# A change to a kernel

A Trainium2 kernel in raw Bass. Each change is traced through the code before it is run; then its result is given, and at the end why.

## The inputs

The reference program's inputs, by name, type and shape:

~~~text
x: float32 [64, 64, 256]
cond_1024: float32 [64, 256]
L0_cond_W_q: float32 [256, 256]
L0_cond_b_q: float32 [256]
L0_cond_W_kv: float32 [256, 512]
L0_cond_b_kv: float32 [512]
L0_cond_no_op_k: float32 [1, 16, 1, 16]
L0_cond_no_op_v: float32 [1, 16, 1, 16]
L0_cond_W_proj: float32 [256, 256]
L0_cond_b_proj: float32 [256]
L1_cond_W_z: float32 [256, 256]
L1_cond_U_z: float32 [256, 256]
L1_cond_C_z: float32 [256, 256]
L1_cond_b_z: float32 [256]
L1_cond_W_r: float32 [256, 256]
L1_cond_U_r: float32 [256, 256]
L1_cond_C_r: float32 [256, 256]
L1_cond_b_r: float32 [256]
L1_cond_W: float32 [256, 256]
L1_cond_U: float32 [256, 256]
L1_cond_C: float32 [256, 256]
L1_cond_b: float32 [256]
~~~

## The kernel

This version passes the check below.

~~~python
from contextlib import ExitStack
import concourse.bass as bass
from concourse import mybir
F32 = mybir.dt.float32
F32R = mybir.dt.float32r
F16 = mybir.dt.float16
I32 = mybir.dt.int32
BF16 = mybir.dt.bfloat16
ALU = mybir.AluOpType
ACT = mybir.ActivationFunctionType
P = 128
HEADS = 16
HALF = 8
GB = 8
TS = 16
GS = 4
BQ, NK, NV, BKV, BP, BZ, BR, BC = 0, 2, 4, 6, 10, 12, 14, 16
BIAS_ROWS = 18
H_SCALE = 2.0 ** 10
U_TOP = 2.0 ** 14
Z, R, C = 0, 1, 2
def build(nc, x, cond, consts, W_q, b_q, W_kv, b_kv, no_op_k, no_op_v, W_proj, b_proj,
          W_z, U_z, C_z, b_z, W_r, U_r, C_r, b_r, W, U, C_, b, out):
    B, T, D = x.shape
    KC = D // P
    G = B // GB
    SLICES = T // TS
    PAIRS = TS // 2
    HD = D // HEADS
    assert B == 64 and KC == 2 and HD * HALF == P and GB * HEADS == P and G == 8
    with ExitStack() as ctx:
        def sb(name, shape, dt=F32):
            return ctx.enter_context(nc.sbuf_tensor(name, shape, dt))
        def sem(name):
            return ctx.enter_context(nc.semaphore(name))
        ps = ctx.enter_context(nc.psum_tensor("ps", [P, 8, 512], F32))
        cst = sb("cst", [P, P + HALF + GB])
        ident = cst[:, 0:P]
        head_mask = cst[:, P:P + HALF]
        batch_mask = cst[:, P + HALF:]
        bias_rows = sb("bias_rows", [BIAS_ROWS, P])
        cond_sb = sb("cond_sb", [B, D])
        wq = sb("wq", [P, KC, D])
        wkv = sb("wkv", [P, KC, 2 * D])
        wp = sb("wp", [P, KC, D])
        w_in = [sb(f"w_in{g}", [P, KC, D]) for g in range(3)]
        w_rec = [sb(f"w_rec{g}", [P, KC, D]) for g in range(3)]
        w_hi = [sb(f"w_hi{g}", [P, KC, D], F32R) for g in range(3)]
        w_lo = [sb(f"w_lo{g}", [P, KC, D], F32R) for g in range(3)]
        u_part = [[sb(f"u{g}_{n}", [P, KC, D], F16) for n in range(2)] for g in range(3)]
        w_cond = [sb(f"w_cond{g}", [P, KC, D]) for g in range(3)]
        xn = sb("xn", [P, 2, PAIRS, D])
        bias = sb("bias", [P, BIAS_ROWS])
        condT = sb("condT", [P, KC, B])
        wqT = sb("wqT", [P, 2, D])
        kv_off = sb("kv_off", [P, 4])
        dkv = sb("dkv", [P, 4, B])
        blk = sb("blk", [P, 4, B, HALF])
        dq = sb("dq", [P, KC, G, 2, GB * HALF])
        s_off = sb("s_off", [P, G])
        nproj = sb("nproj", [P, G, D])
        x_off = sb("x_off", [P, KC])
        vcond = sb("vcond", [P, 3, KC, B])
        zeros = sb("zeros", [P, 512], BF16)
        xT = sb("xT", [P, KC, T, B])
        x_hi = sb("x_hi", [P, KC, T, B], F32R)
        x_lo = sb("x_lo", [P, KC, T, B], F32R)
        w1 = sb("w1", [P, G, TS * GB])
        w1m = sb("w1m", [P, G, TS * GB])
        hs = sb("hs", [P, 2, KC, B])
        h16 = [sb(f"h16_{n}", [P, KC, B], F16) for n in range(2)]
        r_g = sb("r_g", [P, KC, B])
        z_g = sb("z_g", [P, KC, B])
        c_g = sb("c_g", [P, KC, B])
        rh = sb("rh", [P, KC, B])
        rh16 = [sb(f"rh16_{n}", [P, KC, B], F16) for n in range(2)]
        u_max = sb("u_max", [P, 3])
        u_top = sb("u_top", [P, 3])
        u_pow = sb("u_pow", [P, 3])
        u_scale = sb("u_scale", [P, 3])
        scale = sb("scale", [P, 3])
        unscale = sb("unscale", [P, 3])
        keep = sb("keep", [P, KC, B])
        zc = sb("zc", [P, KC, B])
        y = sb("y", [P, 2, KC, 2, B])
        small_in = sem("small_in")
        bias_in = sem("bias_in")
        attn_in = sem("attn_in")
        x_in = [sem(f"x_in{s}") for s in range(SLICES)]
        gru_in = sem("gru_in")
        out_done = sem("out_done")
        pe_prep = sem("pe_prep")
        act_prep = sem("act_prep")
        dve_prep = sem("dve_prep")
        turn_ready = sem("turn_ready")
        xT_act = sem("xT_act")
        xT_dve = sem("xT_dve")
        score_ready = sem("score_ready")
        w1_ready = sem("w1_ready")
        w1m_ready = sem("w1m_ready")
        attn_ready = sem("attn_ready")
        x1_ready = sem("x1_ready")
        clean = sem("clean")
        v_ready = sem("v_ready")
        seeded = [sem("seeded_z"), sem("seeded_r"), sem("seeded_c")]
        hs_ready = [sem(f"hs_ready{k}") for k in range(KC)]
        h16_ready = [[sem(f"h16_{n}_ready{k}") for k in range(KC)] for n in range(2)]
        r_pre = [sem(f"r_pre{k}") for k in range(KC)]
        z_pre = [sem(f"z_pre{k}") for k in range(KC)]
        c_pre = [sem(f"c_pre{k}") for k in range(KC)]
        r_ready = [sem(f"r_ready{k}") for k in range(KC)]
        z_ready = sem("z_ready")
        c_ready = [sem(f"c_ready{k}") for k in range(KC)]
        rh_ready = [sem(f"rh_ready{k}") for k in range(KC)]
        rh16_ready = [[sem(f"rh16_{n}_ready{k}") for k in range(KC)] for n in range(2)]
        projected = sem("projected")
        u_max_ready = sem("u_max_ready")
        u_top_ready = sem("u_top_ready")
        scale_ready = sem("scale_ready")
        x_hi_ready = sem("x_hi_ready")
        x_lo_ready = sem("x_lo_ready")
        split = sem("split")
        w_split = sem("w_split")
        zc_ready = [sem(f"zc_ready{k}") for k in range(KC)]
        y_ready = sem("y_ready")
        yT_ready = sem("yT_ready")
        o_ready = sem("o_ready")
        GATE_BANK = {R: 0, Z: 2, C: 4}
        YT_BANK = 6
        GROUPS = T // GS
        assert GROUPS % 2 == 0 and GROUPS >= 4
        def gate(g, m, par, v, n=1):
            at = (par * GS + v) * B
            return ps[:, GATE_BANK[g] + m, at:at + n * B]
        def gate_both(g, par, v, n=1):
            at = (par * GS + v) * B
            return ps[:, GATE_BANK[g]:GATE_BANK[g] + KC, at:at + n * B]
        def pair_of(p):
            return xT[:, :, bass.ds(2 * p, 2), :].rearrange("p k t b -> p k (t b)")
        def value(eng, v):
            return v if isinstance(v, int) else eng.snap(v)
        def groups(eng, body):
            body(0, 0, first=True)
            with eng.Fori(0, GROUPS // 2 - 1) as i:
                body(2 * i + 1, 1)
                body(2 * i + 2, 0)
            body(GROUPS - 1, 1, last=True)
        block = ctx.enter_context(nc.Block())
        @block.sync
        def _(sp):
            sp.dma_start(cst[:], consts).then_inc(small_in, 16)
            sp.dma_start(cond_sb[:], cond).then_inc(small_in, 16)
            for s in range(SLICES):
                if s >= 2:
                    sp.wait_ge(turn_ready, 4 * (s - 1))
                for q in range(2):
                    src = x[:, s * TS:(s + 1) * TS, :].rearrange("b (i q) d -> q b i d", q=2)[q]
                    sp.dma_start(xn[q * B:(q + 1) * B, s % 2], src).then_inc(x_in[s], 16)
            with sp.Fori(0, T // 2) as pair:
                sp.wait_ge(o_ready, pair + 1)
                for q in range(2):
                    dst = out.rearrange("b (i q) (k e) -> q b i k e", q=2, k=KC)[q][:, bass.ds(pair, 1)]
                    src = pair_of(pair)[q * B:(q + 1) * B]
                    sp.dma_start(dst.rearrange("b i k e -> b (i k) e"), src).then_inc(out_done, 16)
            sp.wait_ge(out_done, 16 * T)
        @block.tensor
        def _(pe):
            mm = nc.tensor.matmul
            pe.wait_ge(small_in, 16 * 2)
            for k in range(KC):
                nc.tensor.transpose(ps[:, 0, k * B:(k + 1) * B], cond_sb[:, k * P:(k + 1) * P], ident[0:B, 0:B])
            pe.wait_ge(bias_in, 16 * 8)
            nc.tensor.transpose(ps[:, 0, 256:256 + BIAS_ROWS], bias_rows[:],
                                ident[0:BIAS_ROWS, 0:BIAS_ROWS]).then_inc(pe_prep, 1)
            pe.wait_ge(attn_in, 16 * 3)
            for j in range(2):
                for k in range(KC):
                    i = nc.tensor.transpose(ps[:, 1, j * D + k * P:j * D + (k + 1) * P],
                                            wq[:, k, j * P:(j + 1) * P], ident)
            i.then_inc(pe_prep, 1)
            pe.wait_ge(dve_prep, 1)
            for o in range(4):
                for k in range(KC):
                    i = mm(ps[:, 2, o * B:(o + 1) * B], wkv[:, k, o * P:(o + 1) * P], condT[:, k, :],
                           start=(k == 0), stop=(k == KC - 1))
            i.then_inc(pe_prep, 1)
            pe.wait_ge(dve_prep, 2)
            for m in range(KC):
                for j in range(2):
                    mm(ps[:, 3, m:m + 1], wp[:, j, m * P:(m + 1) * P], bias[:, NV + j:NV + j + 1],
                       start=(j == 0), stop=(j == 1))
            pe.wait_ge(dve_prep, 5)
            for g in range(G):
                for j in range(2):
                    i = mm(ps[j * 64:(j + 1) * 64, 3, 8 + g:9 + g], blk[:, j, g * GB:(g + 1) * GB, :],
                           bias[:, BQ + j:BQ + j + 1], start=True, stop=True)
            i.then_inc(pe_prep, 1)
            pe.wait_ge(act_prep, 1)
            for k in range(KC):
                for j in range(2):
                    mm(ps[:, 4 + 2 * k + j, :], wqT[:, j, k * P:(k + 1) * P], blk[:, j],
                       start=True, stop=True).then_inc(pe_prep, 1)
            pe.wait_ge(dve_prep, 6)
            for g in range(G):
                if g == 2:
                    pe.wait_ge(act_prep, 1)
                if g == 4:
                    pe.wait_ge(dve_prep, 7)
                for j in range(2):
                    i = mm(ps[j * 64:(j + 1) * 64, g // 2, (g % 2) * D:(g % 2 + 1) * D],
                           blk[:, 2 + j, g * GB:(g + 1) * GB, :], wp[:, j, :], start=True, stop=True)
                if g % 2:
                    i.then_inc(pe_prep, 1)
            def turn(s):
                pe.wait_ge(x_in[s], 32)
                for q in range(4):
                    if q == 0 and s == 0:
                        pe.wait_ge(act_prep, 4)
                        pe.wait_ge(dve_prep, 10)
                    elif q % 2 == 0:
                        pe.wait_ge(xT_act, 2 * s + q // 2)
                    elif 2 * s + q // 2:
                        pe.wait_ge(xT_dve, 2 * s + q // 2)
                    for k in range(KC):
                        for p in range(2):
                            i = nc.tensor.transpose(
                                ps[:, q % 2, k * 256 + p * P:k * 256 + (p + 1) * P],
                                xn[:, s % 2, 2 * q + p, k * P:(k + 1) * P], ident)
                    i.then_inc(turn_ready, 1)
            turn(0)
            for s in range(SLICES):
                pe.wait_ge(xT_act, 2 * s + 2)
                pe.wait_ge(xT_dve, 2 * s + 2)
                if s:
                    pe.wait_ge(w1_ready, G * s)
                for g in range(G):
                    for k in range(KC):
                        i = mm(ps[:, 2 + g // 4, (g % 4) * P:(g % 4 + 1) * P], dq[:, k, g],
                               xT[:, k, s * TS:(s + 1) * TS, g * GB:(g + 1) * GB],
                               start=(k == 0), stop=(k == KC - 1))
                    if g % 4 == 3:
                        i.then_inc(score_ready, 1)
                if s < SLICES - 1:
                    turn(s + 1)
                for gh in range(2):
                    pe.wait_ge(w1m_ready, 2 * s + gh + 1)
                    for m in range(KC):
                        if gh == 0 and m == 0 and s:
                            pe.wait_ge(x1_ready, 4 * s)
                        bank = ps[:, 4 + gh * 2 + m].rearrange("p (t c) -> p t c", c=4 * GB)
                        for gl in range(4):
                            i = mm(bank[:, :, gl * GB:(gl + 1) * GB],
                                   nproj[:, gh * 4 + gl, m * P:(m + 1) * P], w1m[:, gh * 4 + gl],
                                   start=True, stop=True)
                        i.then_inc(attn_ready, 1)
            pe.wait_ge(gru_in, 16 * 9)
            pe.wait_ge(x1_ready, 4 * SLICES)
            for g in range(3):
                for m in range(KC):
                    for k in range(KC):
                        i = mm(ps[:, 7, (g * KC + m) * B:(g * KC + m + 1) * B],
                               w_cond[g][:, k, m * P:(m + 1) * P], condT[:, k, :],
                               start=(k == 0), stop=(k == KC - 1))
            i.then_inc(pe_prep, 1)
            for bank in range(6):
                i = mm(ps[:, bank, :], zeros[:, 0:P], zeros[:], start=True, stop=True)
            i.then_inc(clean, 1)
            def add(dst, lhsT, rhs):
                return mm(dst, lhsT, rhs, start=False, stop=False, skip_group_check=True)
            PASSES = [(m, k, n) for m in range(KC) for k in range(KC) for n in range(3)]
            def project(g, which, grp, par):
                for m, k, n in PASSES[which]:
                    w, xp = ((w_hi, x_hi), (w_lo, x_hi), (w_hi, x_lo))[n]
                    i = add(gate(g, m, par, 0, GS), w[g][:, k, m * P:(m + 1) * P],
                        xp[:, k, bass.ds(grp * GS, GS), :].rearrange("p t b -> p (t b)"))
                if g == C and which.stop == len(PASSES):
                    i.then_inc(projected, 1)
            def recur(g, par, v, n, parts, ready, one_more, done=None):
                for k in range(KC):
                    pe.wait_ge(ready[n][k], one_more)
                    for w in range(2 - n):
                        for m in range(KC):
                            i = add(gate(g, m, par, v), u_part[g][w][:, k, m * P:(m + 1) * P], parts[n][:, k])
                            if done and k == KC - 1:
                                i.then_inc(done[m], 1)
            WHILE_RH = [None, slice(2, 3), slice(5, 6), slice(8, 10)]
            WHILE_H = [((R, slice(0, 6)), (C, slice(0, 2))),
                       ((R, slice(6, 12)), (C, slice(3, 5))),
                       ((Z, slice(0, 6)), (C, slice(6, 8))),
                       ((Z, slice(6, 12)), (C, slice(10, 12)))]
            def group(grp, par, first=False, last=False):
                for v in range(GS):
                    one_more = value(pe, GS * grp + v + 1)
                    recur(R, par, v, 0, h16, h16_ready, one_more)
                    if v == 1 and not last:
                        pe.wait_ge(seeded[Z], grp + 2)
                    recur(Z, par, v, 0, h16, h16_ready, one_more)
                    recur(R, par, v, 1, h16, h16_ready, one_more, r_pre)
                    recur(Z, par, v, 1, h16, h16_ready, one_more, z_pre)
                    if not (first and v < 2):
                        pair = 2 * grp + v // 2 - 1
                        if v % 2 == 0:
                            pe.wait_ge(y_ready, 2 * pair + 2)
                            if not first:
                                pe.wait_ge(o_ready, pair)
                        i = nc.tensor.transpose(ps[:, YT_BANK, (v % 2) * P:(v % 2 + 1) * P],
                                                y[:, (v // 2 + 1) % 2, v % 2].rearrange("p t b -> p (t b)"), ident)
                        if v % 2:
                            i.then_inc(yT_ready, 1)
                    if WHILE_RH[v] and not last:
                        project(C, WHILE_RH[v], grp + 1, 1 - par)
                    recur(C, par, v, 0, rh16, rh16_ready, one_more)
                    recur(C, par, v, 1, rh16, rh16_ready, one_more, c_pre)
                    if not last:
                        for g, which in WHILE_H[v]:
                            if v == 0:
                                pe.wait_ge(seeded[g], grp + 2)
                            if g == Z:
                                pe.wait_ge(z_ready, one_more)
                            if g == C:
                                pe.wait_ge(c_ready[PASSES[which][-1][0]], one_more)
                            project(g, which, grp + 1, 1 - par)
            pe.wait_ge(x_lo_ready, 4 * SLICES)
            pe.wait_ge(w_split, 6)
            for g in (R, Z, C):
                pe.wait_ge(seeded[g], 1)
                project(g, slice(0, len(PASSES)), 0, 0)
            groups(pe, group)
            pe.wait_ge(y_ready, T)
            pe.wait_ge(o_ready, T // 2 - 1)
            for k in range(KC):
                i = nc.tensor.transpose(ps[:, YT_BANK, k * P:(k + 1) * P],
                                        y[:, 1, k].rearrange("p t b -> p (t b)"), ident)
            i.then_inc(yT_ready, 1)
        @block.scalar
        def _(act):
            for src, dst in ((W_kv, wkv), (W_q, wq), (W_proj, wp)):
                act.dma_start(dst[:], src.rearrange("(k p) n -> p k n", p=P)).then_inc(attn_in, 16)
            for src, dst in ((U_z, w_rec[Z]), (W_r, w_in[R]), (U_r, w_rec[R]), (W, w_in[C]), (U, w_rec[C]),
                             (W_z, w_in[Z]), (C_r, w_cond[R]), (C_z, w_cond[Z]), (C_, w_cond[C])):
                act.dma_start(dst[:], src.rearrange("(k p) n -> p k n", p=P)).then_inc(gru_in, 16)
            act.wait_ge(pe_prep, 2)
            nc.scalar.copy(wqT[:].rearrange("p j c -> p (j c)"), ps[:, 1, :]).then_inc(act_prep, 1)
            act.wait_ge(pe_prep, 6)
            nc.scalar.copy(dq[:, 0, :, 0, :], ps[:, 4].rearrange("p (g n) -> p g n", g=G))
            nc.scalar.copy(dq[:, 0, :, 1, :], ps[:, 5].rearrange("p (g n) -> p g n", g=G)).then_inc(act_prep, 1)
            for n in range(2):
                act.wait_ge(pe_prep, 9 + n)
                nc.scalar.copy(nproj[:, 2 * n:2 * n + 2, :].rearrange("p g e -> p (g e)"),
                               ps[:, n, :]).then_inc(act_prep, 1)
            def turned(s, which=(0, 2)):
                for q in which:
                    act.wait_ge(turn_ready, 4 * s + q + 1)
                    nc.scalar.copy(
                        xT[:, :, bass.ds(s * TS + 4 * q, 4), :].rearrange("p k t b -> p k (t b)"),
                        ps[:, 0].rearrange("p (k n) -> p k n", k=KC)).then_inc(xT_act, 1)
            def softmax(s, gh):
                for g in range(4 * gh, 4 * gh + 4):
                    if g % 4 == 0:
                        act.wait_ge(score_ready, 2 * s + g // 4 + 1)
                    nc.scalar.activation(w1[:, g], ps[:, 2 + g // 4, (g % 4) * P:(g % 4 + 1) * P],
                                         ACT.Sigmoid, bias=s_off[:, g:g + 1]).then_inc(w1_ready, 1)
            def round_x1(s):
                for gh in range(2):
                    for m in range(KC):
                        act.wait_ge(x1_ready, 4 * s + 2 * gh + m + 1)
                        cols = slice(4 * GB * gh, 4 * GB * (gh + 1))
                        nc.scalar.copy(x_hi[:, m, bass.ds(s * TS, TS), cols],
                                       xT[:, m, bass.ds(s * TS, TS), cols]).then_inc(x_hi_ready, 1)
            act.wait_ge(dve_prep, 7)
            turned(0)
            with act.Fori(0, SLICES - 1) as s:
                softmax(s, 0)
                turned(s + 1, (0,))
                softmax(s, 1)
                turned(s + 1, (2,))
                round_x1(s)
            softmax(SLICES - 1, 0)
            softmax(SLICES - 1, 1)
            round_x1(SLICES - 1)
            def seed(g, par):
                nc.scalar.copy(
                    gate_both(g, par, 0, GS).rearrange("p k (t b) -> p k t b", t=GS),
                    vcond[:, g].rearrange("p k (u b) -> p k u b", u=1).broadcast_to([P, KC, GS, B])
                ).then_inc(seeded[g], 1)
            act.wait_ge(v_ready, 2)
            act.wait_ge(clean, 1)
            for g in (R, Z, C):
                seed(g, 0)
            def copy_pair(pair):
                act.wait_ge(yT_ready, pair + 1)
                nc.scalar.copy(pair_of(pair), ps[:, YT_BANK, 0:D].rearrange("p (k e) -> p k e", k=KC)
                               ).then_inc(o_ready, 1)
            def group(grp, par, first=False, last=False):
                for v in range(GS):
                    one_more = value(act, GS * grp + v + 1)
                    if v == 0 and not last:
                        act.wait_ge(projected, grp + 1)
                        seed(C, 1 - par)
                    for m in range(KC):
                        act.wait_ge(r_pre[m], one_more)
                        nc.scalar.activation(r_g[:, m], gate(R, m, par, v), ACT.Sigmoid,
                                             scale=unscale[:, R:R + 1]).then_inc(r_ready[m], 1)
                    if v == 0 and not last:
                        seed(R, 1 - par)
                    act.wait_ge(z_pre[KC - 1], one_more)
                    nc.scalar.activation(z_g[:], gate_both(Z, par, v), ACT.Sigmoid,
                                         scale=unscale[:, Z:Z + 1]).then_inc(z_ready, 1)
                    for m in range(KC):
                        act.wait_ge(c_pre[m], one_more)
                        nc.scalar.activation(c_g[:, m], gate(C, m, par, v), ACT.Tanh,
                                             scale=unscale[:, C:C + 1]).then_inc(c_ready[m], 1)
                    if v == 0 and not last:
                        seed(Z, 1 - par)
                    if v % 2 and not (first and v < 2):
                        copy_pair(2 * grp + v // 2 - 1)
            groups(act, group)
            copy_pair(T // 2 - 1)
        @block.vector
        def _(dve):
            def per_column(v, n):
                return v.rearrange("p (c u) -> p c u", u=1).broadcast_to([P, v.shape[1], n])
            nc.vector.memset(zeros[:], 0.0)
            dve.wait_ge(pe_prep, 1)
            nc.vector.tensor_copy(condT[:].rearrange("p k b -> p (k b)"),
                                  ps[:, 0, 0:KC * B]).then_inc(dve_prep, 1)
            nc.vector.tensor_copy(bias[:], ps[:, 0, 256:256 + BIAS_ROWS]).then_inc(dve_prep, 1)
            dve.wait_ge(dve_prep, 2)
            nc.vector.tensor_tensor(kv_off[:], bias[:, BKV:BKV + 4], bias[:, NK:NK + 4],
                                    ALU.subtract).then_inc(dve_prep, 1)
            dve.wait_ge(dve_prep, 3)
            dve.wait_ge(pe_prep, 3)
            nc.vector.tensor_tensor(dkv[:], ps[:, 2, 0:4 * B].rearrange("p (o b) -> p o b", o=4),
                                    per_column(kv_off[:], B), ALU.add).then_inc(dve_prep, 1)
            dve.wait_ge(dve_prep, 4)
            for first in (0, 2):
                for o in (first, first + 1):
                    i = nc.vector.tensor_tensor(
                        blk[:, o], per_column(dkv[:, o], HALF),
                        head_mask.rearrange("p (u h) -> p u h", u=1).broadcast_to([P, B, HALF]), ALU.mult)
                i.then_inc(dve_prep, 1)
            dve.wait_ge(gru_in, 16 * 9)
            for g in range(3):
                nc.vector.tensor_reduce(u_max[:, g:g + 1], w_rec[g][:].rearrange("p k n -> p (k n)"),
                                        mybir.AxisListType.X, ALU.max,
                                        apply_absolute_value=True).then_inc(u_max_ready, 1)
            dve.wait_ge(pe_prep, 4)
            nc.vector.tensor_copy(s_off[:], ps[:, 3, 8:8 + G])
            nc.vector.tensor_tensor(x_off[:], ps[:, 3, 0:KC], bias[:, BP:BP + KC],
                                    ALU.add).then_inc(dve_prep, 1)
            dve.wait_ge(pe_prep, 8)
            for j in range(2):
                i = nc.vector.tensor_copy(dq[:, 1, :, j, :], ps[:, 6 + j].rearrange("p (g n) -> p g n", g=G))
            i.then_inc(dve_prep, 1)
            for n in range(2):
                dve.wait_ge(pe_prep, 11 + n)
                nc.vector.tensor_copy(nproj[:, 4 + 2 * n:6 + 2 * n, :].rearrange("p g e -> p (g e)"),
                                      ps[:, 2 + n, :]).then_inc(dve_prep, 1)
            dve.wait_ge(u_top_ready, 1)
            nc.vector.tensor_scalar(u_pow[:].bitcast(I32), u_top[:].bitcast(I32), 0x7F800000, None,
                                    ALU.bitwise_and).then_inc(scale_ready, 1)
            dve.wait_ge(scale_ready, 1)
            nc.vector.tensor_scalar(unscale[:], u_pow[:], 2.0 ** -40, 1 / (U_TOP * H_SCALE),
                                    ALU.max, ALU.mult).then_inc(scale_ready, 1)
            dve.wait_ge(scale_ready, 2)
            nc.vector.reciprocal(scale[:], unscale[:]).then_inc(scale_ready, 1)
            dve.wait_ge(scale_ready, 3)
            nc.vector.tensor_scalar(u_scale[:], scale[:], 1 / H_SCALE, None, ALU.mult).then_inc(scale_ready, 1)
            dve.wait_ge(dve_prep, 10)
            def turned(s, q):
                dve.wait_ge(turn_ready, 4 * s + q + 1)
                nc.vector.tensor_copy(
                    xT[:, :, bass.ds(s * TS + 4 * q, 4), :].rearrange("p k t b -> p k (t b)"),
                    ps[:, 1].rearrange("p (k n) -> p k n", k=KC)).then_inc(xT_dve, 1)
            def mask(s, gh):
                dve.wait_ge(w1_ready, G * s + 4 * gh + 4)
                nc.vector.tensor_tensor(
                    w1m[:, 4 * gh:4 * gh + 4].rearrange("p g (t b) -> p (g t) b", b=GB),
                    w1[:, 4 * gh:4 * gh + 4].rearrange("p g (t b) -> p (g t) b", b=GB),
                    batch_mask.rearrange("p (u b) -> p u b", u=1).broadcast_to([P, 4 * TS, GB]),
                    ALU.mult).then_inc(w1m_ready, 1)
            def block_of(s, gh, m):
                return slice(None), m, bass.ds(s * TS, TS), slice(4 * GB * gh, 4 * GB * (gh + 1))
            def residual(s):
                for gh in range(2):
                    for m in range(KC):
                        dve.wait_ge(attn_ready, 4 * s + 2 * gh + m + 1)
                        cols = xT[block_of(s, gh, m)]
                        nc.vector.scalar_tensor_tensor(
                            out=cols, in0=ps[:, 4 + 2 * gh + m].rearrange("p (t c) -> p t c", t=TS),
                            scalar=x_off[:, m:m + 1], in1=cols,
                            op0=ALU.add, op1=ALU.add).then_inc(x1_ready, 1)
                for gh in range(2):
                    for m in range(KC):
                        dve.wait_ge(x_hi_ready, 4 * s + 2 * gh + m + 1)
                        at = block_of(s, gh, m)
                        nc.vector.tensor_tensor(x_lo[at], xT[at], x_hi[at].bitcast(F32),
                                                ALU.subtract).then_inc(x_lo_ready, 1)
            for q in (1, 3):
                turned(0, q)
            with dve.Fori(0, SLICES - 1) as s:
                for gh in range(2):
                    turned(s + 1, 2 * gh + 1)
                    mask(s, gh)
                residual(s)
            for gh in range(2):
                mask(SLICES - 1, gh)
            residual(SLICES - 1)
            dve.wait_ge(pe_prep, 13)
            nc.vector.tensor_tensor(
                vcond[:].rearrange("p g k b -> p (g k) b"),
                ps[:, 7, 0:6 * B].rearrange("p (o b) -> p o b", o=6),
                per_column(bias[:, BZ:BZ + 6], B), ALU.add).then_inc(v_ready, 1)
            dve.wait_ge(v_ready, 1)
            for g in range(3):
                i = nc.vector.tensor_scalar(vcond[:, g], vcond[:, g], scale[:, g:g + 1], None, ALU.mult)
            i.then_inc(v_ready, 1)
            for k in range(KC):
                nc.vector.memset(hs[:, 1, k], 0.0).then_inc(hs_ready[k], 1)
                for n in range(2):
                    nc.vector.memset(h16[n][:, k], 0.0).then_inc(h16_ready[n][k], 1)
            def in_parts(whole, a, b, op, whole_ready, parts, parts_ready, count):
                for k in range(KC):
                    if a is zc:
                        dve.wait_ge(zc_ready[k], count - 1)
                    else:
                        dve.wait_ge(r_ready[k], count)
                    nc.vector.tensor_tensor(parts[0][:, k], a[:, k], b[:, k], op).then_inc(parts_ready[0][k], 1)
                for k in range(KC):
                    nc.vector.tensor_tensor(whole[:, k], a[:, k], b[:, k], op).then_inc(whole_ready[k], 1)
                for k in range(KC):
                    dve.wait_ge(whole_ready[k], count)
                    nc.vector.tensor_tensor(parts[1][:, k], whole[:, k], parts[0][:, k],
                                            ALU.subtract).then_inc(parts_ready[1][k], 1)
            def group(grp, par, first=False, last=False):
                for v in range(GS):
                    t = GS * grp + v
                    one_more, two_more = value(dve, t + 1), value(dve, t + 2)
                    now, prev = hs[:, v % 2], hs[:, (v + 1) % 2]
                    in_parts(rh, r_g, prev, ALU.mult, rh_ready, rh16, rh16_ready, one_more)
                    dve.wait_ge(z_ready, one_more)
                    nc.vector.scalar_tensor_tensor(out=keep[:], in0=z_g[:], scalar=1.0, in1=prev,
                                                   op0=ALU.subtract, op1=ALU.mult)
                    for k in range(KC):
                        dve.wait_ge(c_ready[k], one_more)
                        nc.vector.scalar_tensor_tensor(out=zc[:, k], in0=z_g[:, k], scalar=H_SCALE, in1=c_g[:, k],
                                                       op0=ALU.mult, op1=ALU.mult).then_inc(zc_ready[k], 1)
                    in_parts(now, zc, keep, ALU.subtract, hs_ready, h16, h16_ready, two_more)
                    slot = v // 2
                    if v % 2 == 0 and not first:
                        dve.wait_ge(yT_ready, 2 * grp + slot - 1)
                    nc.vector.scalar_tensor_tensor(
                        out=y[:, slot, :, v % 2], in0=now, scalar=1 / H_SCALE,
                        in1=xT[:, :, bass.ds(t, 1), :].rearrange("p k t b -> p k (t b)"),
                        op0=ALU.mult, op1=ALU.add).then_inc(y_ready, 1)
            groups(dve, group)
        @block.gpsimd
        def _(pool):
            tt, copy = nc.gpsimd.tensor_tensor, nc.gpsimd.tensor_copy
            done = [0]
            def after(i):
                i.then_inc(split, 1)
                done[0] += 1
                pool.wait_ge(split, done[0])
            for src, at, n in ((b_q, BQ, 2), (no_op_k, NK, 2), (no_op_v, NV, 2), (b_kv, BKV, 4),
                               (b_proj, BP, 2), (b_z, BZ, 2), (b_r, BR, 2), (b, BC, 2)):
                pool.dma_start(bias_rows[at:at + n, :], src).then_inc(bias_in, 16)
            pool.wait_ge(u_max_ready, 3)
            nc.gpsimd.partition_all_reduce(u_top[:], u_max[:], P, bass.bass_isa.ReduceOp.max
                                           ).then_inc(u_top_ready, 1)
            pool.wait_ge(scale_ready, 4)
            for g in range(3):
                for whole, by, hi, lo in ((w_in[g], scale, w_hi[g][:], w_lo[g][:]),
                                          (w_rec[g], u_scale, u_part[g][0][:], u_part[g][1][:])):
                    after(nc.gpsimd.tensor_scalar(whole[:], whole[:], by[:, g:g + 1], None, ALU.mult))
                    after(copy(hi, whole[:]))
                    tt(lo, whole[:], hi.bitcast(F32) if whole is w_in[g] else hi, ALU.subtract).then_inc(w_split, 1)
_INS = ["x", "cond_1024", "L0_cond_W_q", "L0_cond_b_q", "L0_cond_W_kv", "L0_cond_b_kv",
        "L0_cond_no_op_k", "L0_cond_no_op_v", "L0_cond_W_proj", "L0_cond_b_proj",
        "L1_cond_W_z", "L1_cond_U_z", "L1_cond_C_z", "L1_cond_b_z",
        "L1_cond_W_r", "L1_cond_U_r", "L1_cond_C_r", "L1_cond_b_r",
        "L1_cond_W", "L1_cond_U", "L1_cond_C", "L1_cond_b"]
_ROWS = {"b_q", "b_kv", "no_op_k", "no_op_v", "b_proj", "b_z", "b_r", "b"}
def kernel(**inputs):
    import numpy as np
    import concourse.bacc as bacc
    from concourse.bass_utils import run_bass_kernel_spmd
    nc = bacc.Bacc("TRN2", target_bir_lowering=False, num_devices=1)
    arrays, args = {}, []
    def give(name, a):
        a = np.ascontiguousarray(a)
        arrays[name] = a
        return nc.dram_tensor(name, a.shape, mybir.dt.from_np(a.dtype), kind="ExternalInput").ap()
    p = np.arange(P)
    consts = np.concatenate([np.eye(P), p[:, None] // 16 == np.arange(HALF),
                             p[:, None] // HALF % GB == np.arange(GB)], axis=1).astype(np.float32)
    for name in _INS:
        a = np.asarray(inputs[name])
        if name.split("cond_", 1)[-1] in _ROWS:
            a = a.reshape(-1, P)
        args.append(give("in_" + name, a))
        if name == "cond_1024":
            args.append(give("in_consts", consts))
    shape = np.asarray(inputs["x"]).shape
    args.append(nc.dram_tensor("out_0", shape, F32, kind="ExternalOutput").ap())
    build(nc, *args)
    r = run_bass_kernel_spmd(nc, [arrays], core_ids=[0])
    return r.results[0]["out_0"]
~~~

## The check

Each version is built for the chip and then run in the instruction-level simulator with its race detector on. The run must end, and the outputs must be finite and agree with the reference within bounds. A version can fail by a data race, a semaphore race, a deadlock, NaN or inf, wrong values, a read of memory that it has not written, or a refusal by the build. The simulator fills memory that was never written with NaN and refuses most reads of bytes that still belong to an earlier tile.

## Change 1, to the kernel above

~~~diff
--- before.py
+++ after.py
@@ -47,7 +47,8 @@
         w_rec = [sb(f"w_rec{g}", [P, KC, D]) for g in range(3)]
         w_hi = [sb(f"w_hi{g}", [P, KC, D], F32R) for g in range(3)]
         w_lo = [sb(f"w_lo{g}", [P, KC, D], F32R) for g in range(3)]
-        u_part = [[sb(f"u{g}_{n}", [P, KC, D], F16) for n in range(2)] for g in range(3)]
+        u_part = {g: [sb(f"u{g}_{n}", [P, KC, D], F16 if g == Z else BF16) for n in range(2 if g == Z else 3)]
+                  for g in (Z, R, C)}
         w_cond = [sb(f"w_cond{g}", [P, KC, D]) for g in range(3)]
         xn = sb("xn", [P, 2, PAIRS, D])
         bias = sb("bias", [P, BIAS_ROWS])
@@ -74,12 +75,12 @@
         c_g = sb("c_g", [P, KC, B])
         rh = sb("rh", [P, KC, B])
         rh16 = [sb(f"rh16_{n}", [P, KC, B], F16) for n in range(2)]
-        u_max = sb("u_max", [P, 3])
-        u_top = sb("u_top", [P, 3])
-        u_pow = sb("u_pow", [P, 3])
-        u_scale = sb("u_scale", [P, 3])
-        scale = sb("scale", [P, 3])
-        unscale = sb("unscale", [P, 3])
+        u_max = sb("u_max", [P, 1])
+        u_top = sb("u_top", [P, 1])
+        u_pow = sb("u_pow", [P, 1])
+        u_scale = sb("u_scale", [P, 1])
+        scale = sb("scale", [P, 1])
+        unscale = sb("unscale", [P, 1])
         keep = sb("keep", [P, KC, B])
         zc = sb("zc", [P, KC, B])
         y = sb("y", [P, 2, KC, 2, B])
@@ -278,7 +279,7 @@
             def recur(g, par, v, n, parts, ready, one_more, done=None):
                 for k in range(KC):
                     pe.wait_ge(ready[n][k], one_more)
-                    for w in range(2 - n):
+                    for w in range(len(u_part[g]) - n):
                         for m in range(KC):
                             i = add(gate(g, m, par, v), u_part[g][w][:, k, m * P:(m + 1) * P], parts[n][:, k])
                             if done and k == KC - 1:
@@ -400,16 +401,16 @@
                     for m in range(KC):
                         act.wait_ge(r_pre[m], one_more)
                         nc.scalar.activation(r_g[:, m], gate(R, m, par, v), ACT.Sigmoid,
-                                             scale=unscale[:, R:R + 1]).then_inc(r_ready[m], 1)
+                                             scale=1 / H_SCALE).then_inc(r_ready[m], 1)
                     if v == 0 and not last:
                         seed(R, 1 - par)
                     act.wait_ge(z_pre[KC - 1], one_more)
                     nc.scalar.activation(z_g[:], gate_both(Z, par, v), ACT.Sigmoid,
-                                         scale=unscale[:, Z:Z + 1]).then_inc(z_ready, 1)
+                                         scale=unscale[:, 0:1]).then_inc(z_ready, 1)
                     for m in range(KC):
                         act.wait_ge(c_pre[m], one_more)
                         nc.scalar.activation(c_g[:, m], gate(C, m, par, v), ACT.Tanh,
-                                             scale=unscale[:, C:C + 1]).then_inc(c_ready[m], 1)
+                                             scale=1 / H_SCALE).then_inc(c_ready[m], 1)
                     if v == 0 and not last:
                         seed(Z, 1 - par)
                     if v % 2 and not (first and v < 2):
@@ -440,10 +441,8 @@
                         head_mask.rearrange("p (u h) -> p u h", u=1).broadcast_to([P, B, HALF]), ALU.mult)
                 i.then_inc(dve_prep, 1)
             dve.wait_ge(gru_in, 16 * 9)
-            for g in range(3):
-                nc.vector.tensor_reduce(u_max[:, g:g + 1], w_rec[g][:].rearrange("p k n -> p (k n)"),
-                                        mybir.AxisListType.X, ALU.max,
-                                        apply_absolute_value=True).then_inc(u_max_ready, 1)
+            nc.vector.tensor_reduce(u_max[:], w_rec[Z][:].rearrange("p k n -> p (k n)"), mybir.AxisListType.X,
+                                    ALU.max, apply_absolute_value=True).then_inc(u_max_ready, 1)
             dve.wait_ge(pe_prep, 4)
             nc.vector.tensor_copy(s_off[:], ps[:, 3, 8:8 + G])
             nc.vector.tensor_tensor(x_off[:], ps[:, 3, 0:KC], bias[:, BP:BP + KC],
@@ -513,7 +512,8 @@
                 per_column(bias[:, BZ:BZ + 6], B), ALU.add).then_inc(v_ready, 1)
             dve.wait_ge(v_ready, 1)
             for g in range(3):
-                i = nc.vector.tensor_scalar(vcond[:, g], vcond[:, g], scale[:, g:g + 1], None, ALU.mult)
+                i = nc.vector.tensor_scalar(vcond[:, g], vcond[:, g],
+                                            scale[:, 0:1] if g == Z else H_SCALE, None, ALU.mult)
             i.then_inc(v_ready, 1)
             for k in range(KC):
                 nc.vector.memset(hs[:, 1, k], 0.0).then_inc(hs_ready[k], 1)
@@ -565,16 +565,25 @@
             for src, at, n in ((b_q, BQ, 2), (no_op_k, NK, 2), (no_op_v, NV, 2), (b_kv, BKV, 4),
                                (b_proj, BP, 2), (b_z, BZ, 2), (b_r, BR, 2), (b, BC, 2)):
                 pool.dma_start(bias_rows[at:at + n, :], src).then_inc(bias_in, 16)
-            pool.wait_ge(u_max_ready, 3)
+            pool.wait_ge(u_max_ready, 1)
             nc.gpsimd.partition_all_reduce(u_top[:], u_max[:], P, bass.bass_isa.ReduceOp.max
                                            ).then_inc(u_top_ready, 1)
-            pool.wait_ge(scale_ready, 4)
-            for g in range(3):
-                for whole, by, hi, lo in ((w_in[g], scale, w_hi[g][:], w_lo[g][:]),
-                                          (w_rec[g], u_scale, u_part[g][0][:], u_part[g][1][:])):
-                    after(nc.gpsimd.tensor_scalar(whole[:], whole[:], by[:, g:g + 1], None, ALU.mult))
-                    after(copy(hi, whole[:]))
-                    tt(lo, whole[:], hi.bitcast(F32) if whole is w_in[g] else hi, ALU.subtract).then_inc(w_split, 1)
+            for g in (R, C, Z):
+                if g == Z:
+                    pool.wait_ge(scale_ready, 4)
+                    nc.gpsimd.tensor_scalar(w_rec[g][:], w_rec[g][:], u_scale[:, 0:1], None, ALU.mult)
+                after(nc.gpsimd.tensor_scalar(w_in[g][:], w_in[g][:], scale[:, 0:1] if g == Z else H_SCALE,
+                                              None, ALU.mult))
+                after(copy(w_hi[g][:], w_in[g][:]))
+                tt(w_lo[g][:], w_in[g][:], w_hi[g][:].bitcast(F32), ALU.subtract).then_inc(w_split, 1)
+                for part in u_part[g][:-1]:
+                    after(copy(part[:], w_rec[g][:]))
+                    if part is u_part[Z][0]:
+                        tt(u_part[g][-1][:], w_rec[g][:], part[:], ALU.subtract).then_inc(w_split, 1)
+                    else:
+                        after(tt(w_rec[g][:], w_rec[g][:], part[:], ALU.subtract))
+                if g != Z:
+                    copy(u_part[g][-1][:], w_rec[g][:]).then_inc(w_split, 1)
 _INS = ["x", "cond_1024", "L0_cond_W_q", "L0_cond_b_q", "L0_cond_W_kv", "L0_cond_b_kv",
         "L0_cond_no_op_k", "L0_cond_no_op_v", "L0_cond_W_proj", "L0_cond_b_proj",
         "L1_cond_W_z", "L1_cond_U_z", "L1_cond_C_z", "L1_cond_b_z",
~~~

### Trace

1. The hunks in the diff's order.
   - `u_part`: becomes a dict; Z keeps two F16 tensors, R and C get three BF16 tensors each.
   - `u_max`, `u_top`, `u_pow`, `u_scale`, `scale`, `unscale`: width 3 becomes width 1.
   - `recur`: `range(2 - n)` becomes `range(len(u_part[g]) - n)`; touches gate banks 0 to 5 and, through `done`, `r_pre`, `z_pre`, `c_pre`.
   - ACT activations: R and C scale by the immediate `1 / H_SCALE`, Z by `unscale[:, 0:1]`.
   - DVE maximum: one `tensor_reduce` over `w_rec[Z]`; `u_max_ready` ends at 1.
   - DVE `vcond`: the scalar is `scale[:, 0:1]` for Z, `H_SCALE` otherwise.
   - Pool: waits `u_max_ready` 1, then splits in order R, C, Z; touches `w_in`, `w_rec`, `w_hi`, `w_lo`, `u_part`, `split`, `w_split`, `scale_ready`.

2. `u_part` space and keys. Four F16 tensors for R and C become six BF16 ones, each KC * D = 512 elements, 1024 bytes per partition, so growth is 2 KiB; the six small tensors shrink. The sum of the large buffers per partition depends on T; growth is small. All uses index by g, then w, and the dict holds the keys 0, 1 and 2. Closed.

3. Do the narrowed statistics still match? `tensor_reduce(u_max[:], ...)` writes [P, 1], and `partition_all_reduce(u_top[:], u_max[:], P, ...)` reads all of it. `u_pow`, `unscale`, `scale` and `u_scale` follow elementwise with `scale_ready` counts 1 to 4 unchanged. No remaining read uses column 1 or 2: the uses are `unscale[:, 0:1]`, `scale[:, 0:1]` and `u_scale[:, 0:1]`. Every byte is written before its read. ACT reads `unscale` only after `act.wait_ge(v_ready, 2)`, which DVE raises after its `scale_ready` waits. Closed.

4. Does Pool start R early on weights not yet loaded? `pool.wait_ge(u_max_ready, 1)` follows DVE's `dve.wait_ge(gru_in, 16 * 9)`, which means all nine weight loads have landed. R and C need no scale tensor, because they use the immediate `H_SCALE`. Z waits `scale_ready` 4. No cycle arises: DVE needs only `u_top_ready` from Pool, which is raised before the splits. Closed.

5. The Pool split, by hand. For R: scale `w_in` (after), copy `w_hi` (after), subtract into `w_lo` (`w_split` 1). Then the loop over two parts: copy part 0 (after), `w_rec -= part 0` (after), copy part 1 (after), `w_rec -= part 1` (after), then the last copy into part 2 (`w_split` 2). C brings it to 4. For Z, `u_part[Z][:-1]` holds one tensor, so `part is u_part[Z][0]` holds and `u_part[Z][1]` is written; `w_split` goes to 6. PE's `pe.wait_ge(w_split, 6)` matches.

6. Z's `tensor_scalar` on `w_rec[Z]` carries no increment. Is it finished before `copy(part[:], w_rec[g][:])`? Two later Pool instructions are waited for through `split` in between. The Trainium skill's GPSIMD page says that each core serves its own 16 partitions and starts the next instruction after finishing its share, so the waits on those two later instructions cover the `tensor_scalar` too. Closed.

7. Scaling. `hs` holds H_SCALE times h, so R and C sum `H_SCALE * (Wx + cond) + U * (H_SCALE * h)`, and `1 / H_SCALE` in the activation undoes it. `rh` is r times `hs`, the same factor. Z keeps `u_scale = scale / H_SCALE`. Three BF16 parts carry about 24 bits of U. The arithmetic as designed is right.

8. Operand legality: BF16 stationary with F16 moving in `add(gate(g, m, par, v), u_part[g][w][...], parts[n][:, k])`. Both are 2-byte types; the Trainium skill does not say whether the pair may differ. This stays an open risk at the build.

9. `recur` with its new trip count. The lines are `for w in range(len(u_part[g]) - n):`, `for m in range(KC):`, and `if done and k == KC - 1: i.then_inc(done[m], 1)`. The increment sits inside the w loop. `done` is passed only with n = 1.
   - Before: `range(2 - 1)` has one trip, so `done[m]` rises by 1 per time step.
   - Now for Z: `range(2 - 1)`, still one.
   - Now for R and C: `range(3 - 1)`, two trips, w = 0 and w = 1.
   Does the increment of w = 0 release the reader too soon?

10. First step, t = 0, R, n = 1, k = 1. The issue order is w0 m0 (`r_pre[0]` = 1), w0 m1 (`r_pre[1]` = 1), w1 m0 (`r_pre[0]` = 2), w1 m1 (`r_pre[1]` = 2). ACT runs `act.wait_ge(r_pre[m], one_more)` with `one_more` = 1, then `nc.scalar.activation(r_g[:, m], gate(R, m, par, v), ...)`. The wait is met at w0 m0. The matmul w1 m0 then accumulates into the same `gate(R, 0, 0, 0)`, bank 0, columns 0 to 63, while ACT reads them. Nothing orders that write with the read: PE waits on no ACT semaphore between w0 and w1.

11. Later steps. Step 1 needs `r_pre[0]` >= 2, which step 0 already reached, so ACT may read step 1's gate before PE's step 1 passes at all, held only by what ACT itself waited for earlier. At t = 2 the wait is 3 and step 1's first increment gives 3. The lead grows by one per step. `c_pre` behaves the same in bank 4: at t = 0 Tanh can read before the w1 matmul, and DVE then uses `c_g` early. `z_pre` remains right.

12. Is it a semaphore race instead? All increments of `r_pre[0]` come from PE matmuls, which the TensorE page says start and complete in program order, so the value 1 always comes from the same instruction. Each wait has one definite increment that meets it; it is simply the wrong one. No wait lacks its increments, so no hang follows from the surplus.

13. The PSUM page of the Trainium skill adds that a TensorE write and a ScalarE read on the same bank and quadrant at once are a collision, and warns to guard by bank. The read in step 10 violates this on the very bank PE is still accumulating into.

14. Remaining places: `v_ready` still ends at 2, `seeded` and `projected` are untouched, and the `WHILE_RH` and `WHILE_H` passes are unchanged.

15. Weighing. The first fault met on every schedule is the read of `gate(R, 0, 0, 0)` released by the first of two increments, with the w = 1 matmul unordered to it. Missing low terms and stale gates would also harm values, but the race comes first. A refusal over mixed 16-bit operands is the main alternative. The forecast is a data race on PSUM bank 0 at time step 0.

Verdict before the run: it fails with a data race (chance of passing: 3 in 100).

### Result

The version failed with a data race.

~~~text
PsumBankConflict: PSUM bank conflict (core 0): Activation READ(ps) and the earlier PE WRITE(ps) both use PSUM bank 0, partitions 0-31, and nothing orders them: the earlier instruction is PE instruction #328 and engine Activation is only synchronized with PE instructions through #326.
Prior Instruction I-493 :  PE Matmult out=[dt.float32@ps_set:[[4096, 128], [1, 64]]] in=[dt.float16@h16_1_set+64:[[128, 128], [1, 64]], dt.bfloat16@u1_1_set+256:[[512, 128], [1, 128]]] start_tensor_calc=False stop_tensor_calc=False tile_size=(128, 128) tile_position=(0, 0)  update:S[r_pre0]++1
Current Instruction I-1903 : ACT Activation wait:S[r_pre0]>=1 out=[dt.float32@r_g_set:[[128, 128], [1, 64]]] in=[dt.float32@ps_set:[[4096, 128], [1, 64]], 0, 0.0009765625, 0] func=ActivationFunctionType.Sigmoid  update:S[r_ready0]++1
~~~

## Trying a fix

Steps 9 and 10 found this fault. The update `S[r_pre0]++1` on instruction #328, with weights `u1_1_set+256` (w = 1), is the second increment; ACT I-1903 waits only for `S[r_pre0]>=1`, synchronized through #326. The increment belongs on the last w alone, for `c_pre` also.

~~~diff
--- before.py
+++ after.py
@@ -283,5 +283,5 @@
                         for m in range(KC):
                             i = add(gate(g, m, par, v), u_part[g][w][:, k, m * P:(m + 1) * P], parts[n][:, k])
-                            if done and k == KC - 1:
+                            if done and k == KC - 1 and w == len(u_part[g]) - n - 1:
                                 i.then_inc(done[m], 1)
             WHILE_RH = [None, slice(2, 3), slice(5, 6), slice(8, 10)]
~~~

With n = 1 the last w is 1 for R and C and 0 for Z, so each `done[m]` rises once per step, at the final matmul into its bank. The counts again equal `one_more`, and both R and C gates are closed before ACT reads them. The remaining risks are numerical agreement with the mixed BF16 and F16 operands and the unwaited Pool `tensor_scalar` on `w_rec[Z]`, which later waited Pool instructions follow. Both look sound. Chance of passing: 90 in 100.

The patched version passed the check.

The run confirms that one increment per gate half and time step, on the last w, orders the Sigmoid read after the sums; it was not run on a chip. The patch cures the fault and keeps all three BF16 parts. One phrase of the forecast is wrong: "at the final matmul into its bank". Later `recur` and `project` calls write that bank too; the increment sits on the step's last matmul into `gate(g, m, par, v)`.

## Why change 1 failed

The rule is that the count a reader waits for must not be reached before the last matmul into what it reads has completed. The unmodified kernel ran `range(2 - n)`, one trip at n = 1, so one increment per step.

A chip could be harmed (not run): by the Trainium skill's PSUM page, a TensorE write overlapping a ScalarE read on one bank and quadrant raises `PSUM_COLLISION` and corrupts reads. Without overlap, ACT could still miss a low-order term.

The trace in hindsight. The forecast before the first run was right; steps 9 and 10 decided it. "The lead grows by one per step" in step 11 holds only for the surplus in the semaphore's count: `act.wait_ge(z_pre[KC - 1], one_more)` still keeps ACT within one time step of PE. The runs settle the doubt of step 8 as far as the build and simulator go: the reported matmul pairs a `dt.float16` with a `dt.bfloat16` operand and was not refused, and the patched version's values passed. The surplus counts of step 11 and the `c_pre` case in bank 4 follow from the same lines but are not named by the message; the patched version has neither.

To carry over. When a change adds trips to an accumulation loop that also raises a completion semaphore, recount the increments per step against the reader's wait, and check that the increment which meets the wait comes from the last matmul into the gate being read, or from a later one. One increment per step on that matmul does this; with several per step, a wait on that semaphore has to reach the one on that matmul or a later one.
